# A change to a kernel

A Trainium2 kernel in raw Bass. Each change is traced through the code before it is run; then its result is given, and at the end why.

## The inputs

From the reference program:

~~~python
kernel_name = 'mk_prb_d1_jaxref_r2_206248'
_drawn_inputs = setup_inputs
def setup_inputs(seed: int=0):
    np.random.seed(seed)
    _w = jnp.asarray
    def _L0_attn_setup():
        import jax, jax.numpy as jnp
        import numpy as np
        B, L, E, H = (4, 2048, 512, 16)
        D = E // H
        EPS = 0.0001
        key = jax.random.key(seed)
        k1, k2, k3 = jax.random.split(key, 3)
        x = jax.random.normal(k1, (B, L, E), dtype=jnp.float32)
        W_qkv = jax.random.normal(k2, (E, 3 * E), dtype=jnp.float32) * (1.0 / np.sqrt(E))
        b_qkv = jnp.zeros((3 * E,), dtype=jnp.float32)
        W_out = jax.random.normal(k3, (E, E), dtype=jnp.float32) * (1.0 / np.sqrt(E))
        b_out = jnp.zeros((E,), dtype=jnp.float32)
        return {'x': x, 'W_qkv': W_qkv, 'b_qkv': b_qkv, 'W_out': W_out, 'b_out': b_out}
    _L0_attn_in = _L0_attn_setup()
    def _L0_ffn_setup():
        import jax, jax.numpy as jnp
        import numpy as np
        N_EXPERT_CAPACITY = 2
        key = jax.random.key(seed)
        k1, k2, k3, k4 = jax.random.split(key, 4)
        B, S, D, E, F = (8, 512, 512, 8, 1024)
        x = jax.random.normal(k1, (B, S, D), dtype=jnp.float32)
        choice_w = jax.random.uniform(k2, (E, D), dtype=jnp.float32, minval=-1.0, maxval=1.0) * (1.0 / np.sqrt(D))
        w1 = jax.random.uniform(k3, (E, D, F), dtype=jnp.float32, minval=-1.0, maxval=1.0) * (1.0 / np.sqrt(D))
        w2 = jax.random.uniform(k4, (E, F, D), dtype=jnp.float32, minval=-1.0, maxval=1.0) * (1.0 / np.sqrt(F))
        return {'x': x, 'choice_w': choice_w, 'w1': w1, 'w2': w2}
    _L0_ffn_in = _L0_ffn_setup()
    _d = {'L0_attn_x': _L0_attn_in['x'], 'L0_attn_W_qkv': _L0_attn_in['W_qkv'], 'L0_attn_b_qkv': _L0_attn_in['b_qkv'], 'L0_attn_W_out': _L0_attn_in['W_out'], 'L0_attn_b_out': _L0_attn_in['b_out'], 'L0_ffn_choice_w': _L0_ffn_in['choice_w'], 'L0_ffn_w1': _L0_ffn_in['w1'], 'L0_ffn_w2': _L0_ffn_in['w2']}
    _x0 = _d['L0_attn_x']
    _d['L0_attn_x'] = jax.random.normal(jax.random.fold_in(jax.random.key(seed), 1), (2, 4096, 512), dtype=_x0.dtype)
    del _x0
    return _d
def setup_inputs(seed=0):
    import zlib
    import numpy as np
    out = dict(_drawn_inputs(seed))
    spreads = {'L0_attn_b_qkv': (0.0, 0.1), 'L0_attn_b_out': (0.0, 0.1)}
    factors = {}
    for name, (base, spread) in spreads.items():
        noise = np.random.default_rng([zlib.crc32(name.encode()), seed]).standard_normal(out[name].shape)
        drawn = base * np.exp(spread * noise) if base else spread * noise
        out[name] = jnp.asarray(drawn.astype(out[name].dtype))
    for name, factor in factors.items():
        out[name] = (out[name] * factor).astype(out[name].dtype)
    return out
~~~

## The kernel

This version passes the check below. Parts that the changes do not touch are left out, as marked.

~~~python
from contextlib import ExitStack
import numpy as np
import concourse.bass as bass
from concourse import mybir
ALU = mybir.AluOpType
ACT = mybir.ActivationFunctionType
AX = mybir.AxisListType
F32 = mybir.dt.float32
F32R = mybir.dt.float32r
BF16 = mybir.dt.bfloat16
I32 = mybir.dt.int32
P = 128
B, L, D = 2, 4096, 512
H, HD = 16, 32
E, F = 8, 1024
CAP = L * 2 // E
KD = D // P
G = KD
HPG = P // HD
KF = F // P
BLK = 512
TPB = BLK // P
NBLK = L // BLK
NT = L // P
ROW = D + E
LN_EPS = 1e-5
NORM_EPS = 1e-4
UNITS = B * CAP // BLK
HALVES = CAP // BLK
SLOT_TILES = CAP // P
BITS = 30
VW = P + 2
CON_LOADS = 4 + KD
HALF = D // 2
Q, K, V, O = range(4)
AHEAD, DMA_AHEAD = 1, 16
ROUTE = BITS + 4
C_IDENT, C_BLOCK, C_LOWER, C_IOTA, C_COS, C_SIN, C_EIGHT, C_TILE, C_PCOL, C_HEAD, C_END = np.cumsum(
    [0, P, P, P, P, NT, NT, 8, NT, 1, HPG]).tolist()
def constants():
    p = np.arange(P)
    c = np.zeros((P, C_END), np.float32)
    same = p[:, None] // NT == p[None, :] // NT
    c[:, C_IDENT:C_BLOCK] = np.eye(P)
    c[:, C_BLOCK:C_LOWER] = same
    c[:, C_LOWER:C_IOTA] = same & (p[:, None] < p[None, :])
    c[:, C_IOTA:C_COS] = p[None, :]
    angle = (np.float32(np.pi / 2) * np.arange(L, dtype=np.float32) / np.float32(L)).reshape(NT, P).T
    c[:, C_COS:C_SIN] = np.cos(angle)
# ... lines 50 to 52 left out
    c[:, C_PCOL] = p
    c[:, C_HEAD:C_END] = p[:, None] // HD == np.arange(HPG)[None, :]
    bits = np.zeros((P, NT), np.int32)
    bits[:, :BITS] = 1 << np.arange(BITS - 1, -1, -1)
    return c, bits
class Steps:
    def __init__(self, eng, sem):
        self.eng, self.sem, self.base, self.n, self.outer = eng, sem, 0, 0, []
    def did(self, ins):
        ins.then_inc(self.sem, 1)
        self.n += 1
    def wait(self):
        self.eng.wait_ge(self.sem, self.base + self.n)
    def enter(self, turn, per_turn):
        self.outer.append((self.base, self.n, per_turn))
        self.base, self.n = self.base + self.n + turn * per_turn, 0
    def leave(self, turns):
        base, n, per_turn = self.outer.pop()
        assert self.n == per_turn, f"{self.n} steps in a body of {per_turn}"
        self.base, self.n = base, n + turns * per_turn
def build(nc, x, w_qkv, b_qkv, w_out, b_out, choice_w, w1, w2, consts, bits, out, scratch):
    xf = x.rearrange("b l d -> (b l) d")
    of = out.rearrange("b l d -> (b l) d")
    with ExitStack() as ctx:
        def sem(name):
            return ctx.enter_context(nc.semaphore(name))
        def keep(name, shape, dt=F32):
            return ctx.enter_context(nc.sbuf_tensor(name, shape, dt))
        ps = ctx.enter_context(nc.psum_tensor("ps", [P, 8, 512], F32))
# ... lines 82 to 90 left out
        with ExitStack() as early:
            def sb(name, shape, dt=F32):
                return early.enter_context(nc.sbuf_tensor(name, shape, dt))
# ... lines 94 to 134 left out
        def raw_weights(part):
            return qT[:, part, L // 2:].rearrange("p (k d) -> p k d", k=KD)
        def q_part(pair, par):
            return pair[:, 1, :, :, :].rearrange("p g t c -> p (g t c)")[:, par * D:(par + 1) * D].rearrange(
                "p (g c) -> p g c", g=G)
        with ExitStack() as late:
            def sb(name, shape, dt=F32):
                return late.enter_context(nc.sbuf_tensor(name, shape, dt))
# ... lines 143 to 158 left out
            idx_f = sb("idx_f", [P, 8])
            idx_next = sb("idx_next", [P, B * SLOT_TILES], I32)
            idx = sb("idx", [P, B * SLOT_TILES], I32)
        table_in, con_in = sem("table_in"), sem("con_in")
        w_in = [sem(f"w{part}_in") for part in "qkvo"]
# ... lines 164 to 175 left out
        sums_ready = sem("sums_ready")
        q_hi_ready, q_ready, ctx_done = sem("q_hi_ready"), sem("q_ready"), sem("ctx_done")
        sin_ready, o_raw, o_ready = sem("sin_ready"), sem("o_raw"), sem("o_ready")
        otr_done, oT_hi_ready, oT_ready = sem("otr_done"), sem("oT_hi_ready"), sem("oT_ready")
        out_done, res_ready, fin = sem("out_done"), sem("res_ready"), sem("fin")
        xo_in = [sem(f"xo_in{s}") for s in range(2)]
        out_stored = [sem(f"out_stored{s}") for s in range(2)]
        soft_sub, soft_exp, prob_ready, prob_stored = sem("soft_sub"), sem("soft_exp"), sem("prob_ready"), sem("prob_stored")
        route_dve, route_pe = sem("route_dve"), sem("route_pe")
        rank_out = sem("rank_out")
        w1_in, w2_in = sem("w1_in"), sem("w2_in")
        w1_hi_ready, w1_ready, w2_hi_ready, w2_ready = sem("w1_hi_ready"), sem("w1_ready"), sem("w2_hi_ready"), sem("w2_ready")
        rows_in = [sem(f"rows_in{s}") for s in range(2)]
        list_dve, list_pe, idx_ready, idx_copied = sem("list_dve"), sem("list_pe"), sem("idx_ready"), sem("idx_copied")
        gtr_done, xi_hi_ready, xi_ready = sem("gtr_done"), sem("xi_hi_ready"), sem("xi_ready")
        up_done, silu_done, h_ready = sem("up_done"), sem("silu_done"), sem("h_ready")
        down_done, y_ready = sem("down_done"), sem("y_ready")
        added = [sem(f"added{b}") for b in range(B)]
        block = ctx.enter_context(nc.Block())
        def first(t, n):
            return not isinstance(t, int) or t >= n
        def apart(eng):
            eng.nop(nofuse=True)
        def stage2_steps(eng, step):
            for t in range(2):
                step(t, t % 2)
            with eng.Fori(0, (NT - 4) // 2) as j:
                for s in range(2):
                    step(j * 2 + (2 + s), s)
            for t in range(NT - 2, NT + 2):
                step(t, t % 2)
        @block.sync
        def _(sp):
            for signal in (mm_done, kv_done, vv_ready, q_read, k_read, v_read, lg_read, o_raw, otr_done, out_done, fin, list_pe, idx_ready,
                           silu_done, h_ready, down_done, y_ready):
                sp.sem_inc(signal, AHEAD)
            for signal in (prob_stored, *out_stored):
                sp.sem_inc(signal, DMA_AHEAD)
            def store_normed(j, s):
                sp.wait_ge(xn_ready, j * TPB + (2 * s + 2))
                sp.dma_start(scratch[bass.ds(j * BLK + 2 * s * P, 2 * P), 0:D].rearrange("(t p) d -> p t d", p=P),
                             xn[:, 2 * s:2 * s + 2, :]).then_inc(xn_stored[s], 16)
            def load_x(row):
                sp.dma_start(xq[:, :, :], xf[bass.ds(row, 2 * P), :].rearrange("(t p) d -> p t d", p=P)
                             ).then_inc(x_in, 16)
            def load_weights(part):
                src = w_out if part == O else w_qkv[:, part * D:(part + 1) * D]
                sp.dma_start(raw_weights(part), src.rearrange("(k p) d -> p k d", p=P)).then_inc(w_in[part], 16)
            load_x(0)
            sp.dma_start(xo[:, :, :], xf[2 * P:4 * P, :].rearrange("(t p) d -> p t d", p=P)).then_inc(x_in, 16)
            sp.dma_start(con[:, :], consts).then_inc(table_in, 16)
            sp.dma_start(bit[:, :], bits).then_inc(table_in, 16)
            load_weights(Q)
            load_weights(V)
# ... lines 230 to 242 left out
            def load_w1(e):
                sp.dma_start(w1_raw[:, :, :], w1[bass.ds(e, 1), :, :].rearrange("e (k p) f -> p (e k) f", p=P)
                             ).then_inc(w1_in, 16)
            def load_w2(e):
                sp.dma_start(w2_raw[:, :, :], w2[bass.ds(e, 1), :, :].rearrange("e (k p) d -> p (e k) d", p=P)
                             ).then_inc(w2_in, 16)
            for b in range(B):
# ... lines 250 to 262 left out
                def load_res(t, par):
                    sp.dma_start(xo[:, par, :], xf[bass.ds(b * L + t * P, P), :]).then_inc(xo_in[par], 16)
                for t in range(2):
                    sp.wait_ge(out_stored[t], DMA_AHEAD + b * (NT // 2) * 16)
                    load_res(t, t)
                sp.wait_ge(prob_ready, b + 1)
                sp.dma_start(scratch[bass.ds(b * L, L), D:ROW].rearrange("(t p) e -> p t e", p=P),
                             prob[:, :, :]).then_inc(prob_stored, 16)
                def store_out(t, par):
                    sp.wait_ge(fin, AHEAD + b * NT + t + 1)
                    sp.dma_start(of[bass.ds(b * L + t * P, P), :], xo[:, par, :]).then_inc(out_stored[par], 16)
                with sp.Fori(0, NT // 2 - 1) as j:
                    for par in range(2):
                        store_out(j * 2 + par, par)
                        sp.wait_ge(out_stored[par], DMA_AHEAD + (b * (NT // 2) + j + 1) * 16)
                        load_res(j * 2 + (2 + par), par)
                for par in range(2):
                    store_out(NT - 2 + par, par)
            with sp.Fori(0, E) as e:
                nxt_e = (e + 1) % E
                sp.wait_ge(w1_ready, (e + 1) * KF)
                load_w1(nxt_e)
                sp.wait_ge(w2_ready, (e + 1) * KF)
                load_w2(nxt_e)
            sp.wait_ge(w1_in, 16 * (E + 1))
            sp.wait_ge(w2_in, 16 * (E + 1))
            for s in range(2):
                sp.wait_ge(xn_stored[s], 16 * (B * NBLK + 1))
                sp.wait_ge(out_stored[s], DMA_AHEAD + 16 * B * NT // 2)
            sp.wait_ge(prob_stored, DMA_AHEAD + 16 * B)
            for b in range(B):
                sp.wait_ge(added[b], 16 * E * SLOT_TILES)
        @block.gpsimd
        def _(pool):
            pool.wait_ge(w_hi_ready, 4)
            nc.gpsimd.tensor_tensor(wo_lo[:, :, :], raw_weights(O), wo_hi[:, :, :].bitcast(F32), ALU.subtract
                                    ).then_inc(wo_ready, 1)
            pool.wait_ge(con_in, CON_LOADS * 16)
            with pool.Fori(0, B) as b:
                with pool.Fori(0, NT // 2) as j:
                    for par in range(2):
                        n = b * NT + j * 2 + par
                        pool.wait_ge(xo_in[par], (b * (NT // 2) + j + 1) * 16)
                        nc.gpsimd.tensor_tensor(xo[:, par, :], xo[:, par, :], bo[:, :], ALU.add).then_inc(res_ready, 1)
            def gather(table, col, buf, tt):
                nc.gpsimd.indirect_dma_start(rows[:, buf, tt, :], None, scratch[:, :],
                                             bass.IndirectOffsetOnAxis(ap=table[:, col:col + 1], axis=0)
                                             ).then_inc(rows_in[buf], 16)
            def copy_list():
                nc.gpsimd.tensor_copy(idx[:, :], idx_next[:, :]).then_inc(idx_copied, 1)
            for s in range(2):
                pool.wait_ge(xn_stored[s], 16 * (B * NBLK + 1))
                pool.wait_ge(out_stored[s], DMA_AHEAD + 16 * B * NT // 2)
            pool.wait_ge(prob_stored, DMA_AHEAD + 16 * B)
            pool.wait_ge(idx_ready, AHEAD + 1)
            for tt in range(TPB):
                gather(idx_next, tt, 0, tt)
            pool.wait_ge(idx_ready, AHEAD + B)
            copy_list()
            with pool.Fori(0, E) as e:
                for u in range(UNITS):
                    b = u // HALVES
                    pool.wait_ge(y_ready, AHEAD + e * (UNITS * TPB) + u * TPB)
                    if u == UNITS - 1:
                        pool.wait_ge(idx_ready, AHEAD + e * B + 2 * B)
                    elif u == 0:
                        pool.wait_ge(idx_copied, e + 1)
                    apart(pool)
                    for tt in range(TPB):
                        if u == UNITS - 1:
                            gather(idx_next, tt, 0, tt)
                        else:
                            gather(idx, (u + 1) * TPB + tt, (u + 1) % 2, tt)
                    for tt in range(TPB):
                        pool.wait_ge(y_ready, AHEAD + e * (UNITS * TPB) + (u * TPB + tt + 1))
                        apart(pool)
                        nc.gpsimd.indirect_dma_start(
                            of[:, :], bass.IndirectOffsetOnAxis(ap=idx[:, u * TPB + tt:u * TPB + tt + 1], axis=0),
                            y[:, tt, :], None, compute_op=ALU.add).then_inc(added[b], 16)
                for b in range(B):
                    pool.wait_ge(added[b], (e + 1) * (16 * SLOT_TILES))
                pool.wait_ge(rows_in[0], e * (64 * UNITS // 2) + 64 * (UNITS // 2 + 1))
                apart(pool)
                copy_list()
            pool.wait_ge(rows_in[0], 64 * (E * UNITS // 2 + 1))
        @block.scalar
        def _(act):
            def sqrt(j, s):
                act.wait_ge(var_ready, j * 2 + s + 1)
                nc.scalar.activation(std[:, :], var1[:, :], ACT.Sqrt).then_inc(std_ready, 1)
            def turned_hi(j, t, matmuls, bank=7):
                act.wait_ge(tr_done, j * TPB + t + 1)
                if matmuls is not None:
                    act.wait_ge(mm_done, AHEAD + matmuls)
                nc.scalar.copy(xT_hi[:, :, t * P:(t + 1) * P],
                               ps[:, bank, :].rearrange("p (k c) -> p k c", k=KD)).then_inc(xT_hi_ready, 1)
            sqrt(0, 0)
            sqrt(0, 1)
            for part in (Q, V, K):
                act.wait_ge(w_in[part], 16)
                if part == V:
# ... lines 364 to 366 left out
                if part == Q:
                    for t in range(TPB):
                        turned_hi(0, t, None, 4 + t)
            act.wait_ge(w_in[O], 16)
            nc.scalar.copy(wo_hi[:, :, :], raw_weights(O)).then_inc(w_hi_ready, 1)
# ... lines 372 to 374 left out
                    def q_out(m):
                        act.wait_ge(mm_done, AHEAD + n * 12 + (m + 1))
                        nc.scalar.activation(qT[:, m, bass.ds(i * BLK, BLK)], ps[:, (5, 6, 5, 4)[m], :], ACT.Relu,
                                             bias=bq[:, m:m + 1]).then_inc(q_read, 1)
# ... lines 379 to 389 left out
                def q_hi(t, par):
                    if first(t, 2):
                        act.wait_ge(ctx_done, b * NT + t - 1)
                    nc.scalar.copy(q_part(vv_hi, par), qT[:, :, bass.ds(t * P, P)]).then_inc(q_hi_ready, 1)
# ... lines 394 to 411 left out
            def w1_high(e, m):
                sl = slice(m * P, (m + 1) * P)
                nc.scalar.copy(w1_hi[:, :, sl], w1_raw[:, :, sl]).then_inc(w1_hi_ready, 1)
            def rows_hi(unit, tt):
                act.wait_ge(gtr_done, unit * TPB + tt + 1)
                nc.scalar.copy(xi_hi[:, :, tt * P:(tt + 1) * P],
                               ps[:, 6 + tt % 2, :].rearrange("p (k c) -> p k c", k=KD)).then_inc(xi_hi_ready, 1)
            act.wait_ge(w1_in, 16)
            for m in range(KF):
                w1_high(0, m)
            for tt in range(TPB):
                rows_hi(0, tt)
            with act.Fori(0, E) as e:
                for u in range(UNITS):
                    n = e * UNITS + u
                    for m in range(KF):
                        act.wait_ge(up_done, n * KF + m + 1)
                        act.wait_ge(h_ready, AHEAD + n * KF + max(m - 1, 0))
                        nc.scalar.activation(hf[:, m % 2, :], ps[:, m % 2, :], ACT.Silu).then_inc(silu_done, 1)
                        if u == 0:
                            if m == 0:
                                act.wait_ge(w2_in, (e + 1) * 16)
                                act.wait_ge(down_done, AHEAD + n * TPB)
                            nc.scalar.copy(w2_hi[:, m, :], w2_raw[:, m, :]).then_inc(w2_hi_ready, 1)
                    if u == 0:
                        act.wait_ge(idx_copied, e + 1)
                    else:
                        before = u - 1
                        act.wait_ge(added[before // HALVES],
                                    (e * SLOT_TILES + (before % HALVES + 1) * TPB) * 16)
                    for tt in range(TPB):
                        rows_hi(n + 1, tt)
                        act.wait_ge(down_done, AHEAD + n * TPB + tt + 1)
                        apart(act)
                        nc.scalar.activation(y[:, tt, :], ps[:, 2 + tt % 2, :], ACT.Copy,
                                             scale=rows[:, u % 2, tt, bass.ds(D + e, 1)]).then_inc(y_ready, 1)
                        if u == UNITS - 1:
                            if tt == 0:
                                act.wait_ge(w1_in, e * 16 + 32)
                            for m in (2 * tt, 2 * tt + 1):
                                w1_high(e, m)
        @block.vector
        def _(dve):
            me = Steps(dve, dve_steps)
            def norm_half(j, s, src, loads, reuse):
                dve.wait_ge(x_in, loads * 16)
                for tt in range(2):
                    me.did(nc.vector.bn_stats(stats[:, tt, :], src[:, tt, :]))
                me.wait()
                apart(dve)
                for tt in range(2):
                    me.did(nc.vector.bn_aggr(mv[:, tt, :], stats[:, tt, :]))
                me.wait()
                nc.vector.tensor_scalar(var1[:, :], mv[:, :, 1], LN_EPS, None, ALU.add).then_inc(var_ready, 1)
                dve.wait_ge(std_ready, j * 2 + s + 1)
                me.did(nc.vector.reciprocal(rstd[:, :], std[:, :]))
# ... lines 468 to 482 left out
            def turned_lo(j, t, bank=7):
                dve.wait_ge(xT_hi_ready, j * TPB + t + 1)
                sl = slice(t * P, (t + 1) * P)
                nc.vector.tensor_tensor(xT_lo[:, :, sl], ps[:, bank, :].rearrange("p (k c) -> p k c", k=KD),
                                        xT_hi[:, :, sl].bitcast(F32), ALU.subtract).then_inc(xT_ready, 1)
# ... lines 488 to 506 left out
            N_BLOCK, N_PAIR, N_BATCH, N_EXPERT = 2 * 9 + 2 * TPB, 10, 389, 40
            with dve.Fori(0, B) as b:
# ... lines 509 to 511 left out
                me.wait()
                apart(dve)
                with dve.Fori(0, NBLK) as i:
                    me.enter(i, N_BLOCK)
# ... lines 516 to 518 left out
                    for t in range(TPB):
# ... lines 520 to 529 left out
                        for trig, c in ((0, C_COS), (1, C_SIN)):
                            me.did(nc.vector.tensor_scalar(vv_hi[:, par, :, trig, 0:VW], v,
                                                           con[:, bass.ds(c + i * TPB + t, 1)], None, ALU.mult))
                        me.wait()
                        for trig, c in ((0, C_COS), (1, C_SIN)):
# ... lines 535 to 545 left out
                def softmax_start():
                    me.did(nc.vector.tensor_reduce(top[:, :], logit[:, :, :], AX.X, ALU.max))
                    me.wait()
                    nc.vector.tensor_tensor(logit[:, :, :], logit[:, :, :],
                                            top[:, :].rearrange("p (t e) -> p t e", e=1).to_broadcast([P, NT, E]),
                                            ALU.subtract).then_inc(soft_sub, 1)
                def softmax_end():
# ... lines 553 to 556 left out
                    me.wait()
                    dve.wait_ge(prob_stored, DMA_AHEAD + b * 16)
                    nc.vector.tensor_tensor(prob[:, :, :], logit[:, :, :],
                                            top[:, :].rearrange("p (t e) -> p t e", e=1).to_broadcast([P, NT, E]),
# ... lines 561 to 579 left out
                def q_lo(t, par):
                    dve.wait_ge(q_hi_ready, b * NT + t + 1)
                    nc.vector.tensor_tensor(q_part(vv_lo, par), qT[:, :, bass.ds(t * P, P)],
                                            q_part(vv_hi, par).bitcast(F32), ALU.subtract).then_inc(q_ready, 1)
                q_lo(0, 0)
                softmax_end()
                def search_start():
                    dve.wait_ge(route_pe, b * ROUTE + 1)
                    me.did(nc.vector.tensor_copy(probT[:, :, :].rearrange("p h c -> p (h c)"), ps[:, 7, 0:2 * P]))
                    me.did(nc.vector.memset(thr[:, :], 0))
                    me.wait()
                def count(s):
                    me.did(nc.vector.tensor_tensor(cand[:, :], thr[:, :], bit[:, bass.ds(s, 1)].to_broadcast([P, 2]),
                                                   ALU.bitwise_or))
                    me.wait()
                    for h in range(2):
                        last = nc.vector.tensor_scalar(mark[:, h, :], probT[:, h, :], cand[:, h:h + 1].bitcast(F32),
                                                       None, ALU.is_ge, ALU.add, accum_out=cnt[:, h:h + 1])
                    last.then_inc(route_dve, 1)
                def settle(s):
                    dve.wait_ge(route_pe, b * ROUTE + s + 2)
                    me.did(nc.vector.tensor_scalar(hit[:, :], ps[:, 7, 0:2], float(CAP) - 0.5, None, ALU.is_ge))
                    me.wait()
                    apart(dve)
                    me.did(nc.vector.copy_predicated(thr[:, :], hit[:, :], cand[:, :]))
                    me.wait()
                above, equal = logit[:, :, :].rearrange("p t e -> p (t e)"), probE[:, :, :].rearrange("p e t -> p (e t)")
                above, equal = (a.rearrange("p (h c) -> p h c", h=2) for a in (above, equal))
                def rank_marks():
                    for h in range(2):
                        t_h = thr[:, h:h + 1].bitcast(F32)
                        me.did(nc.vector.tensor_scalar(above[:, h, :], probT[:, h, :], t_h, None, ALU.is_gt, ALU.add,
                                                       accum_out=cnt[:, h:h + 1]))
                        last = nc.vector.tensor_scalar(equal[:, h, :], probT[:, h, :], t_h, None, ALU.is_equal, ALU.add,
                                                       accum_out=cnt[:, 2 + h:3 + h])
                    last.then_inc(route_dve, 1)
# ... lines 616 to 631 left out
                def rank_number():
                    dve.wait_ge(route_pe, b * ROUTE + BITS + 3)
                    me.did(nc.vector.tensor_copy(pre[:, 2:4], ps[:, 7, 0:2]))
                    me.wait()
                    for h in range(2):
                        me.did(nc.vector.tensor_tensor_scan(mark[:, h, :], above[:, h, :], above[:, h, :],
                                                            pre[:, 2 + h:3 + h], ALU.add, ALU.max))
                    me.wait()
                    me.did(nc.vector.tensor_tensor(mark[:, :, :], mark[:, :, :], above, ALU.mult))
                    me.wait()
                    nc.vector.tensor_scalar(mark[:, :, :], mark[:, :, :], -1.0, None, ALU.add).then_inc(route_dve, 1)
                def rank_split():
                    dve.wait_ge(route_pe, b * ROUTE + BITS + 4)
                    rank_i = probT[:, :, :].rearrange("p h c -> p (h c)").bitcast(I32)
                    part_i = mark[:, :, :].rearrange("p h c -> p (h c)").bitcast(I32)
                    nc.vector.tensor_copy(rank_i, ps[:, 7, 0:2 * P]).then_inc(rank_out, 1)
                    dve.wait_ge(rank_out, b + 1)
                    for op, by, dst in ((ALU.bitwise_and, P - 1, rank_lo), (ALU.arith_shift_right, 7, rank_hi)):
                        me.did(nc.vector.tensor_scalar(part_i, rank_i, by, None, op))
                        me.wait()
                        me.did(nc.vector.tensor_copy(dst[:, bass.ds(b, 1), 0:E, :].rearrange("p b e t -> p (b e t)"),
                                                     part_i))
                        me.wait()
                def step(t, par):
# ... lines 656 to 661 left out
                    if not isinstance(t, int) or t < NT:
# ... lines 663 to 668 left out
                        dve.wait_ge(o_raw, AHEAD + b * NT + t + 1)
                        me.did(nc.vector.tensor_scalar(rden[:, :, :], o[:, :, P:P + HPG], NORM_EPS, None, ALU.add))
                        me.wait()
                        me.did(nc.vector.reciprocal(rden[:, :, :], rden[:, :, :]))
# ... lines 673 to 694 left out
                def dve_steps2():
                    for t in range(2):
                        step(t, t % 2)
                    with dve.Fori(0, (NT - 4) // 2) as j:
                        me.enter(j, N_PAIR)
                        for s in range(2):
                            step(j * 2 + (2 + s), s)
                        me.leave((NT - 4) // 2)
                    for t in range(NT - 2, NT + 2):
                        step(t, t % 2)
                dve_steps2()
                rank_split()
                me.leave(B)
            def list_head(e, b, turn):
                r = rank_hi[:, b, bass.ds(e, 1), :].rearrange("p e t -> p t e").to_broadcast([P, NT, 8])
                me.did(nc.vector.tensor_tensor(
                    one_hi[:, :, :], r,
                    con[:, C_EIGHT:C_TILE].rearrange("p (a c) -> p a c", a=1).to_broadcast([P, NT, 8]), ALU.is_equal))
                me.wait()
                dve.wait_ge(list_pe, AHEAD + turn * 4)
                me.did(nc.vector.tensor_tensor(
                    pay[:, :, 0:8], one_hi[:, :, :],
                    con[:, C_TILE:C_PCOL].rearrange("p (t a) -> p t a", a=1).to_broadcast([P, NT, 8]), ALU.mult))
                me.did(nc.vector.tensor_scalar(pay[:, :, 8:16], one_hi[:, :, :], con[:, C_PCOL:C_HEAD], None,
                                               ALU.mult))
            def list_part(e, b, turn, c):
                if c >= 2:
                    dve.wait_ge(list_pe, AHEAD + turn * 4 + c - 1)
                r = rank_lo[:, b, bass.ds(e, 1), c * 8:(c + 1) * 8].rearrange("p e t -> p t e").to_broadcast([P, 8, P])
                nc.vector.tensor_tensor(
                    one_lo[:, c % 2, :, :], r,
                    iota_bf[:, :].rearrange("p (a c) -> p a c", a=1).to_broadcast([P, 8, P]), ALU.is_equal
                ).then_inc(list_dve, 1)
            def list_tail(b, turn, copies):
                dve.wait_ge(list_pe, AHEAD + turn * 4 + 4)
                me.did(nc.vector.tensor_scalar(idx_f[:, :], ps[:, 4, 0:8], float(P), float(b * L), ALU.mult, ALU.add))
                me.wait()
                if copies is not None:
                    dve.wait_ge(idx_copied, copies)
                nc.vector.tensor_tensor(idx_next[:, b * SLOT_TILES:(b + 1) * SLOT_TILES], ps[:, 4, 8:16], idx_f[:, :],
                                        ALU.add).then_inc(idx_ready, 1)
            def w1_low(m, ready):
                dve.wait_ge(w1_hi_ready, ready)
                sl = slice(m * P, (m + 1) * P)
                nc.vector.tensor_tensor(w1_lo[:, :, sl], w1_raw[:, :, sl], w1_hi[:, :, sl].bitcast(F32),
                                        ALU.subtract).then_inc(w1_ready, 1)
            def rows_lo(unit, tt):
                dve.wait_ge(xi_hi_ready, unit * TPB + tt + 1)
                sl = slice(tt * P, (tt + 1) * P)
                nc.vector.tensor_tensor(xi_lo[:, :, sl], ps[:, 6 + tt % 2, :].rearrange("p (k c) -> p k c", k=KD),
                                        xi_hi[:, :, sl].bitcast(F32), ALU.subtract).then_inc(xi_ready, 1)
            for s in range(2):
                dve.wait_ge(out_stored[s], DMA_AHEAD + 16 * B * NT // 2)
                dve.wait_ge(xn_stored[s], 16 * (B * NBLK + 1))
            for b in range(B):
                list_head(0, b, b)
                for c in range(4):
                    list_part(0, b, b, c)
                list_tail(b, b, None)
            for m in range(2):
                w1_low(m, m + 1)
            for tt in range(TPB):
                rows_lo(0, tt)
            for m in range(2, KF):
                w1_low(m, m + 1)
            with dve.Fori(0, E) as e:
                me.enter(e, N_EXPERT)
                for u in range(UNITS):
                    n = e * UNITS + u
                    for m in range(KF):
                        dve.wait_ge(silu_done, AHEAD + n * KF + m + 1)
                        if m == 0:
                            dve.wait_ge(down_done, AHEAD + n * TPB)
                        me.did(nc.vector.tensor_copy(h_hi[:, m, :], hf[:, m % 2, :]))
                        me.wait()
                        nc.vector.tensor_tensor(h_lo[:, m, :], hf[:, m % 2, :], h_hi[:, m, :].bitcast(F32),
                                                ALU.subtract).then_inc(h_ready, 1)
                        if u == 0:
                            dve.wait_ge(w2_hi_ready, e * KF + m + 1)
                            nc.vector.tensor_tensor(w2_lo[:, m, :], w2_raw[:, m, :], w2_hi[:, m, :].bitcast(F32),
                                                    ALU.subtract).then_inc(w2_ready, 1)
                    turn = e * B + (B + u)
                    if u < B:
                        list_head(e + 1, u, turn)
                    for tt in range(TPB):
                        rows_lo(n + 1, tt)
                        if u < B:
                            list_part(e + 1, u, turn, tt)
                        if u == UNITS - 1:
                            for m in (2 * tt, 2 * tt + 1):
                                w1_low(m, e * KF + (KF + m + 1))
                    if u < B:
                        list_tail(u, turn, e + 1)
                me.leave(E)
        @block.tensor
        def _(pe):
            def product(dst, lhs, rhs, start, stop):
                (a_hi, a_lo), (b_hi, b_lo) = lhs, rhs
                nc.tensor.matmul(dst, a_hi, b_hi, start=start, stop=False, skip_group_check=True)
                nc.tensor.matmul(dst, a_hi, b_lo, start=False, stop=False, skip_group_check=True)
                return nc.tensor.matmul(dst, a_lo, b_hi, start=False, stop=stop, skip_group_check=True)
            def pair(ab, *where):
                return tuple(a[where] for a in ab)
            xT, wq, wo = (xT_hi, xT_lo), (wq_hi, wq_lo), (wo_hi, wo_lo)
            al = slice(None)
            def turn_x(j, t, bank=7):
                pe.wait_ge(xn_ready, j * TPB + (t + 1))
                if bank == 7 and not isinstance(j, int):
                    pe.wait_ge(xT_ready, j * TPB + t)
                for k in range(KD):
                    last = nc.tensor.transpose(ps[:, bank, k * P:(k + 1) * P], xn[:, t, k * P:(k + 1) * P], ident)
                last.then_inc(tr_done, 1)
# ... lines 807 to 811 left out
            with pe.Fori(0, B) as b:
# ... lines 813 to 815 left out
                def q_first(half):
                    cols = slice(half * HALF, (half + 1) * HALF)
                    for k in range(KD):
                        last = product(ps[:, 5, cols], pair(wq, al, k, slice(0, P)), pair(xT, al, k, cols),
                                       k == 0, k == KD - 1)
                    if half == 1:
                        last.then_inc(mm_done, 1)
                q_first(0)
                with pe.Fori(0, NBLK) as i:
                    n = b * NBLK + i
                    def kv(t):
                        par = t % 2
                        pe.wait_ge(k_ready, n * TPB + t + 1)
                        pe.wait_ge(vv_ready, AHEAD + n * TPB + t + 1)
                        for g in range(G):
                            cols = slice(g * P, (g + 1) * P)
                            last = product(ps[:, g, 0:2 * VW].rearrange("p (a c) -> p a c", a=2),
                                           pair((k_hi, k_lo), al, par, cols),
                                           pair((vv_hi, vv_lo), al, par, g, al, slice(0, VW)), False, False)
                        last.then_inc(kv_done, 1)
                    pe.wait_ge(xT_ready, (n + 1) * TPB)
                    q_first(1)
                    for m in range(1, KD):
                        if m == 1:
                            pe.wait_ge(lg_read, AHEAD + n * TPB)
                        elif m == 2:
                            pe.wait_ge(q_read, AHEAD + n * KD + 1)
                        else:
                            pe.wait_ge(k_read, AHEAD + n * TPB)
                        for k in range(KD):
                            last = product(ps[:, (5, 6, 5, 4)[m], :], pair(wq, al, k, slice(m * P, (m + 1) * P)),
                                           pair(xT, al, k, al), k == 0, k == KD - 1)
                        last.then_inc(mm_done, 1)
                    for t in range(TPB):
                        tok = slice(t * P, (t + 1) * P)
                        if t == 0:
                            pe.wait_ge(w_ready, 2)
                            pe.wait_ge(q_read, AHEAD + n * KD + 3)
                        else:
                            pe.wait_ge(v_read, AHEAD + n * TPB + t)
                            pe.wait_ge(lg_read, AHEAD + n * TPB + t)
                        for bank, cols in ((5, slice(2 * D, 2 * D + HALF)), (6, slice(2 * D + HALF, 3 * D + E))):
                            for k in range(KD):
                                last = product(ps[:, bank, 0:cols.stop - cols.start], pair(xT, al, k, tok),
                                               pair(wq, al, k, cols), k == 0, k == KD - 1)
                        last.then_inc(mm_done, 1)
                        if t in (0, TPB - 1):
                            turn_x(n + 1, t)
                        if t == 0:
                            pe.wait_ge(w_ready, 3)
                            pe.wait_ge(wo_ready, 1)
                            pe.wait_ge(q_read, AHEAD + n * KD + 4)
                        else:
                            pe.wait_ge(k_read, AHEAD + n * TPB + t)
                        for k in range(KD):
                            last = product(ps[:, 4, :], pair(xT, al, k, tok), pair(wq, al, k, slice(D, 2 * D)),
                                           k == 0, k == KD - 1)
                        last.then_inc(mm_done, 1)
# ... lines 874 to 881 left out
                def exchange(k):
                    pe.wait_ge(route_dve, b * ROUTE + k + 1)
                def step(t, par):
# ... lines 885 to 908 left out
                    if first(t, 2):
                        pe.wait_ge(oT_ready, b * NT + t - 1)
                        pe.wait_ge(fin, AHEAD + b * NT + t - 2)
                        for k in range(KD):
                            last = product(ps[:, 4 + par, :], pair((k_hi, k_lo), al, par, slice(k * P, (k + 1) * P)),
                                           pair(wo, al, k, al), k == 0, k == KD - 1)
                        last.then_inc(out_done, 1)
# ... lines 916 to 933 left out
                pe.wait_ge(rank_out, b + 1)
            def make_list(turn, c):
                if c == 0:
                    pe.wait_ge(idx_ready, AHEAD + turn)
                pe.wait_ge(list_dve, turn * 4 + (c + 1))
                for j in range(8):
                    last = nc.tensor.matmul(ps[:, 4, 0:16], one_lo[:, c % 2, j, :], pay[:, c * 8 + j, :],
                                            start=(c == 0 and j == 0), stop=(c == 3 and j == 7),
                                            skip_group_check=True)
                last.then_inc(list_pe, 1)
            def turn_rows(buf, loaded, before, tt):
                pe.wait_ge(rows_in[buf], loaded)
                if before is not None:
                    pe.wait_ge(xi_ready, before)
                for k in range(KD):
                    last = nc.tensor.transpose(ps[:, 6 + tt % 2, k * P:(k + 1) * P],
                                               rows[:, buf, tt, k * P:(k + 1) * P], ident)
                last.then_inc(gtr_done, 1)
            for b in range(B):
                for c in range(4):
                    make_list(b, c)
            for tt in range(TPB):
                turn_rows(0, 64, tt - 1 if tt >= 2 else None, tt)
            xi, w1s, w2s, hs = (xi_hi, xi_lo), (w1_hi, w1_lo), (w2_hi, w2_lo), (h_hi, h_lo)
            with pe.Fori(0, E) as e:
                for u in range(UNITS):
                    n = e * UNITS + u
                    pe.wait_ge(xi_ready, (n + 1) * TPB)
                    for m in range(KF):
                        if u == 0:
                            pe.wait_ge(w1_ready, e * KF + (m + 1))
                        pe.wait_ge(silu_done, AHEAD + n * KF + max(m - 1, 0))
                        for k in range(KD):
                            last = product(ps[:, m % 2, :], pair(w1s, al, k, slice(m * P, (m + 1) * P)),
                                           pair(xi, al, k, al), k == 0, k == KD - 1)
                        last.then_inc(up_done, 1)
                    for tt in range(TPB):
                        turn_rows((u + 1) % 2, e * 128 + ((u + 1) // 2 + 1) * 64, (n + 1) * TPB + (tt - 1), tt)
                        pe.wait_ge(y_ready, AHEAD + n * TPB + max(tt - 1, 0))
                        for k in range(KF):
                            if tt == 0:
                                pe.wait_ge(h_ready, AHEAD + n * KF + (k + 1))
                                if u == 0:
                                    pe.wait_ge(w2_ready, e * KF + (k + 1))
                            last = product(ps[:, 2 + tt % 2, :], pair(hs, al, k, slice(tt * P, (tt + 1) * P)),
                                           pair(w2s, al, k, al), k == 0, k == KF - 1)
                        last.then_inc(down_done, 1)
                        if u < B:
                            make_list(e * B + (B + u), tt)
_INS = ['L0_attn_x', 'L0_attn_W_qkv', 'L0_attn_b_qkv', 'L0_attn_W_out', 'L0_attn_b_out', 'L0_ffn_choice_w',
        'L0_ffn_w1', 'L0_ffn_w2']
def kernel(**inputs):
    import concourse.bacc as bacc
    from concourse.bass_utils import run_bass_kernel_spmd as run
    nc = bacc.Bacc("TRN2", target_bir_lowering=False, num_devices=1)
    arrays, args = {}, []
    table, bits = constants()
    for name, a in [(n, np.ascontiguousarray(inputs[n])) for n in _INS] + [("consts", table), ("bits", bits)]:
        arrays[f"in_{name}_dram"] = a
        args.append(nc.dram_tensor(f"in_{name}_dram", a.shape, mybir.dt.from_np(a.dtype), kind="ExternalInput").ap())
    args.append(nc.dram_tensor("out_0_dram", (B, L, D), F32, kind="ExternalOutput").ap())
    args.append(nc.dram_tensor("normed_rows", (B * L, ROW), F32, kind="Internal").ap())
    build(nc, *args)
    r = run(nc, [arrays], core_ids=[0])
    return r.results[0]["out_0_dram"]
~~~

## The check

Each version is built for the chip and then run in the instruction-level simulator with its race detector on. The run must end, and the outputs must be finite and agree with the reference within bounds. A version can fail by a data race, a semaphore race, a deadlock, NaN or inf, wrong values, a read of memory that it has not written, or a refusal by the build. The simulator fills memory that was never written with NaN and refuses most reads of bytes that still belong to an earlier tile.

## Change 1, to the kernel above

~~~diff
--- before.py
+++ after.py
@@ -190,7 +190,7 @@
         gtr_done, xi_hi_ready, xi_ready = sem("gtr_done"), sem("xi_hi_ready"), sem("xi_ready")
         up_done, silu_done, h_ready = sem("up_done"), sem("silu_done"), sem("h_ready")
         down_done, y_ready = sem("down_done"), sem("y_ready")
-        added = [sem(f"added{b}") for b in range(B)]
+        added, expert_added = [sem(f"added{b}") for b in range(B)], sem("expert_added")
         block = ctx.enter_context(nc.Block())
         def first(t, n):
             return not isinstance(t, int) or t >= n
@@ -207,7 +207,7 @@
         @block.sync
         def _(sp):
             for signal in (mm_done, kv_done, vv_ready, q_read, k_read, v_read, lg_read, o_raw, otr_done, out_done, fin, list_pe, idx_ready,
-                           silu_done, h_ready, down_done, y_ready):
+                           silu_done, h_ready, down_done, y_ready, expert_added):
                 sp.sem_inc(signal, AHEAD)
             for signal in (prob_stored, *out_stored):
                 sp.sem_inc(signal, DMA_AHEAD)
@@ -308,42 +308,44 @@
                 nc.gpsimd.indirect_dma_start(rows[:, buf, tt, :], None, scratch[:, :],
                                              bass.IndirectOffsetOnAxis(ap=table[:, col:col + 1], axis=0)
                                              ).then_inc(rows_in[buf], 16)
-            def copy_list():
-                nc.gpsimd.tensor_copy(idx[:, :], idx_next[:, :]).then_inc(idx_copied, 1)
+            def copy_list(b):
+                cols = slice(b * SLOT_TILES, (b + 1) * SLOT_TILES)
+                nc.gpsimd.tensor_copy(idx[:, cols], idx_next[:, cols]).then_inc(idx_copied, 1)
             for s in range(2):
                 pool.wait_ge(xn_stored[s], 16 * (B * NBLK + 1))
                 pool.wait_ge(out_stored[s], DMA_AHEAD + 16 * B * NT // 2)
             pool.wait_ge(prob_stored, DMA_AHEAD + 16 * B)
             pool.wait_ge(idx_ready, AHEAD + 1)
+            copy_list(0)
             for tt in range(TPB):
                 gather(idx_next, tt, 0, tt)
-            pool.wait_ge(idx_ready, AHEAD + B)
-            copy_list()
             with pool.Fori(0, E) as e:
                 for u in range(UNITS):
                     b = u // HALVES
                     pool.wait_ge(y_ready, AHEAD + e * (UNITS * TPB) + u * TPB)
-                    if u == UNITS - 1:
-                        pool.wait_ge(idx_ready, AHEAD + e * B + 2 * B)
-                    elif u == 0:
-                        pool.wait_ge(idx_copied, e + 1)
+                    if u % HALVES == 0:
+                        pool.wait_ge(idx_copied, e * B + (b + 1))
+                    if u == 1:
+                        pool.wait_ge(idx_ready, AHEAD + e * B + 2)
+                        apart(pool)
+                        copy_list(1)
+                    elif u == UNITS - 1:
+                        pool.wait_ge(idx_ready, AHEAD + e * B + 3)
+                        pool.wait_ge(added[0], (e + 1) * (16 * SLOT_TILES))
+                        apart(pool)
+                        copy_list(0)
                     apart(pool)
                     for tt in range(TPB):
-                        if u == UNITS - 1:
-                            gather(idx_next, tt, 0, tt)
-                        else:
-                            gather(idx, (u + 1) * TPB + tt, (u + 1) % 2, tt)
+                        col = ((u + 1) % UNITS) * TPB + tt
+                        gather(idx_next, col, (u + 1) % 2, tt)
                     for tt in range(TPB):
                         pool.wait_ge(y_ready, AHEAD + e * (UNITS * TPB) + (u * TPB + tt + 1))
                         apart(pool)
                         nc.gpsimd.indirect_dma_start(
                             of[:, :], bass.IndirectOffsetOnAxis(ap=idx[:, u * TPB + tt:u * TPB + tt + 1], axis=0),
                             y[:, tt, :], None, compute_op=ALU.add).then_inc(added[b], 16)
-                for b in range(B):
-                    pool.wait_ge(added[b], (e + 1) * (16 * SLOT_TILES))
-                pool.wait_ge(rows_in[0], e * (64 * UNITS // 2) + 64 * (UNITS // 2 + 1))
-                apart(pool)
-                copy_list()
+                pool.wait_ge(added[B - 1], (e + 1) * (16 * SLOT_TILES))
+                pool.sem_inc(expert_added, 1)
             pool.wait_ge(rows_in[0], 64 * (E * UNITS // 2 + 1))
         @block.scalar
         def _(act):
@@ -434,7 +436,7 @@
                                 act.wait_ge(down_done, AHEAD + n * TPB)
                             nc.scalar.copy(w2_hi[:, m, :], w2_raw[:, m, :]).then_inc(w2_hi_ready, 1)
                     if u == 0:
-                        act.wait_ge(idx_copied, e + 1)
+                        act.wait_ge(expert_added, AHEAD + e)
                     else:
                         before = u - 1
                         act.wait_ge(added[before // HALVES],
@@ -746,11 +748,10 @@
             for s in range(2):
                 dve.wait_ge(out_stored[s], DMA_AHEAD + 16 * B * NT // 2)
                 dve.wait_ge(xn_stored[s], 16 * (B * NBLK + 1))
-            for b in range(B):
-                list_head(0, b, b)
-                for c in range(4):
-                    list_part(0, b, b, c)
-                list_tail(b, b, None)
+            list_head(0, 0, 0)
+            for c in range(4):
+                list_part(0, 0, 0, c)
+            list_tail(0, 0, None)
             for m in range(2):
                 w1_low(m, m + 1)
             for tt in range(TPB):
@@ -773,18 +774,19 @@
                             dve.wait_ge(w2_hi_ready, e * KF + m + 1)
                             nc.vector.tensor_tensor(w2_lo[:, m, :], w2_raw[:, m, :], w2_hi[:, m, :].bitcast(F32),
                                                     ALU.subtract).then_inc(w2_ready, 1)
-                    turn = e * B + (B + u)
-                    if u < B:
-                        list_head(e + 1, u, turn)
+                    made, of_b, turn = u % HALVES == 0, (u // HALVES + 1) % B, e * B + (u // HALVES + 1)
+                    of_e = e + 1 if of_b == 0 else e
+                    if made:
+                        list_head(of_e, of_b, turn)
                     for tt in range(TPB):
                         rows_lo(n + 1, tt)
-                        if u < B:
-                            list_part(e + 1, u, turn, tt)
+                        if made:
+                            list_part(of_e, of_b, turn, tt)
                         if u == UNITS - 1:
                             for m in (2 * tt, 2 * tt + 1):
                                 w1_low(m, e * KF + (KF + m + 1))
-                    if u < B:
-                        list_tail(u, turn, e + 1)
+                    if made:
+                        list_tail(of_b, turn, e * B + 1)
                 me.leave(E)
         @block.tensor
         def _(pe):
@@ -949,9 +951,8 @@
                     last = nc.tensor.transpose(ps[:, 6 + tt % 2, k * P:(k + 1) * P],
                                                rows[:, buf, tt, k * P:(k + 1) * P], ident)
                 last.then_inc(gtr_done, 1)
-            for b in range(B):
-                for c in range(4):
-                    make_list(b, c)
+            for c in range(4):
+                make_list(0, c)
             for tt in range(TPB):
                 turn_rows(0, 64, tt - 1 if tt >= 2 else None, tt)
             xi, w1s, w2s, hs = (xi_hi, xi_lo), (w1_hi, w1_lo), (w2_hi, w2_lo), (h_hi, h_lo)
@@ -978,8 +979,8 @@
                             last = product(ps[:, 2 + tt % 2, :], pair(hs, al, k, slice(tt * P, (tt + 1) * P)),
                                            pair(w2s, al, k, al), k == 0, k == KF - 1)
                         last.then_inc(down_done, 1)
-                        if u < B:
-                            make_list(e * B + (B + u), tt)
+                        if u % HALVES == 0:
+                            make_list(e * B + (u // HALVES + 1), tt)
 _INS = ['L0_attn_x', 'L0_attn_W_qkv', 'L0_attn_b_qkv', 'L0_attn_W_out', 'L0_attn_b_out', 'L0_ffn_choice_w',
         'L0_ffn_w1', 'L0_ffn_w2']
 def kernel(**inputs):
~~~

### Trace

1. The hunks, in order, with B=2, E=8, TPB=4, CAP=1024, UNITS=4, HALVES=2, SLOT_TILES=8, AHEAD=1.
 - Semaphore `expert_added` is created, and sync presets it to 1.
 - Pool: `copy_list(b)` copies 8 columns of `idx_next` to `idx`. The prologue copies only list 0. All gathers index `idx_next`. Copies move to u=1 (b=1) and u=3 (b=0). The end-of-expert waits on `added[0]` and `rows_in[0]` go, and `sem_inc(expert_added, 1)` comes in.
 - Scalar: at u=0 the wait on `idx_copied` becomes one on `expert_added`.
 - Vector: one prologue list. In the loop, lists are made at u=0 (b=1, expert e) and u=2 (b=0, expert e+1), and `list_tail` waits `e * B + 1`.
 - Tensor: `make_list` (PSUM bank 4) follows the same numbering.

2. Turn numbers. The prologue list is turn 0. Expert e makes turn 2e+1 at u=0 and 2e+2 at u=2: 1, 2 for e=0; 7, 8 for e=3; 15, 16 for e=7. Tensor uses `e * B + (u // HALVES + 1)`, the same values. `make_list` at c=0 waits `idx_ready` at 1+turn, which means lists 0..turn-1 are finished, so bank 4 is free. `list_head` waits `list_pe` at 1+4*turn, which frees `pay` and both `one_lo` slots. The numbering agrees.

3. Do vector's step counts still fit `N_EXPERT` = 40? There are 4*8 `h_hi` copies, plus two lists of 3 (`list_head`) + 1 (`list_tail`): 32+8 = 40. The prologue count is kept dynamically in `me.n`, so dropping one list there only lowers the base. No assert fires.

4. Expert index. At u=2 with e=7, `of_e` is 8. Allocation and fill of that extra rank entry are in omitted lines, but the old loop already read entry 8 for both batches through `list_head(e + 1, u, turn)`; the new one reads it only for batch 0. No new bytes are read there.

5. Values of `idx_copied`. The prologue copy gives 1; expert e gives 2e+2 at u=1 and 2e+3 at u=3. Pool waits 2e+1 at u=0 and 2e+2 at u=2. For e=0 those are 1 and 2; for e=7, 15 and 16. Each is the copy that supplies the columns scattered next: 0..7 at u=0,1 and 8..15 at u=2,3. The scatter index reads are therefore behind a completion wait, as the Trainium skill's GPSIMD page asks where Pool instructions follow each other across cores.

6. Is `idx_next` filled before each gather? The prologue waits `idx_ready` at 2 and takes columns 0..3. At u=0, columns 4..7 belong to that same list. At u=1 pool waits 1+2e+2, list 2e+1, and takes 8..11; at u=2, 12..15 of the same list. At u=3 it waits 1+2e+3, list 2e+2, and `(u + 1) % UNITS` yields columns 0..3 for the next expert. Every column is written first.

7. The removed `rows_in[0]` wait used to prove gathers had finished reading `idx_next` before it was overwritten. What proves it now? Vector rewrites columns 0..7 in `list_tail` at u=2 of expert e. The last gathers there are u=3 of e-1 and u=0 of e. The latter increments `rows_in[1]`; tensor's `turn_rows` at u=0 waits e*128+64, then `gtr_done` goes to scalar, `xi_hi_ready` to vector's `rows_lo` at u=0, earlier in vector's order. The former is met the same way through `rows_in[0]` at e*128+64, which is (e-1)*128+192. For e=0 the prologue `turn_rows(0, 64, ...)` serves.

8. Columns 8..15 are rewritten at u=0 of e+1. Their gathers, u=1 and u=2 of e, are matched by `rows_in[0]` at e*128+128 and `rows_in[1]` at e*128+128, both upstream of vector's `rows_lo` in expert e. The copy out of those columns counts 2e+2, below the 2e+3 that `list_tail` awaits at e+1. At u=2 it awaits 2e+1, exactly the latest copy of columns 0..7. `rows_lo` and `dve.wait_ge(idx_copied, copies)` close both sides.

9. Can a copy overwrite `idx` under a scatter still reading it? `copy_list(0)` at u=3 follows `pool.wait_ge(added[0], (e + 1) * (16 * SLOT_TILES))`: 8 scatters of 16, that is 128 per expert. `copy_list(1)` at u=1 writes columns 8..15, last read in the previous expert and covered by that expert's `added[B - 1]` wait. In-flight scatters at u=1 read columns 0..7, other bytes.

10. Accumulating scatters of two experts may hit the same output rows; the Trainium skill's DMA page warns that an accumulate beside another access of the same bytes loses one. Batch 0 of e+1 starts after pool's `added[0]` wait at u=3 of e; batch 1 after the `added[1]` wait ending e. With e=7 the totals are 1024 each, what sync awaits at the end.

11. `y` reuse. Scalar at u=0 of e waits `expert_added` at 1+e: 1, then 2 after expert 0, 8 at e=7. Pool's increment follows its wait for all `added[1]` scatters, u=3's included. Is the increment unsafe because it is sequencer-only? The PSUM page's objection concerns increments behind engine work not yet complete; here the sequencer has itself awaited the DMA count. Could pool's first increment replace sync's preset? It needs expert 0's `y`, which scalar writes only after passing the wait at 1. No substitution occurs.

12. `rows_in` without pool's wait: a new batch for rows[0] at u=1 waits `y_ready` for unit 0, whose results lie past the transposes that awaited the previous batch in full. Two batches never share the count.

13. Deadlock. Pool at u=1 needs vector's list from u=0, which needs unit 1's rows (gathered at u=0) and unit 0's down products and `y`. Scalar's `y` there needs only `expert_added` from the previous expert. Pool at u=3 needs the list from u=2, whose rows were gathered at u=2, and scatters already issued. Vector's awaited copies come from the prologue or the previous expert. No cycle forms, and e=0 starts on the prologue copy.

14. Operand legality: the copies are int32 SBUF slices on Pool over the same partitions, and the gather tables are one-column slices of an int32 SBUF tensor as before. Bank 4 stays apart from 0..3, 6 and 7 in the loop.

15. The riskiest new access is vector's rewrite of `idx_next` while gathers may still read it; `pe.wait_ge(rows_in[buf], loaded)`, carried to vector by `dve.wait_ge(xi_hi_ready, ...)`, orders it. Next is scalar's rewrite of `y`, ordered by `expert_added`. No fault was found, so the forecast is a pass, with a small remainder for the builder's treatment of `pool.sem_inc` in a loop.

Verdict before the run: it passes the check (chance of passing: 88 in 100).

### Result

The version passed the check. It also gave the right result on a Trainium2 chip.

## Why change 1 passed

A near version failed with a data race:

~~~text
RaceCondition: Single-core race (core 0)
READ(idx) without proper synchronization with prior op WRITE(idx) which is Pool instruction #71, but this READ is only synchronized with Pool instructions through #70.
Prior Instruction I-390 :  PL TensorCopy wait:S[idx_ready]>=2 out=[dt.int32@idx_set:[[16, 128], [1, 8]]] in=[dt.int32@idx_next_set:[[16, 128], [1, 8]]]  update:S[idx_copied]++1
[cut]
~~~

From that version to this one (the hunks that bear on the fault; 6 others are left out):

~~~diff
--- before.py
+++ after.py
@@ -324,4 +324,6 @@
                     b = u // HALVES
                     pool.wait_ge(y_ready, AHEAD + e * (UNITS * TPB) + u * TPB)
+                    if u % HALVES == 0:
+                        pool.wait_ge(idx_copied, e * B + (b + 1))
                     if u == 1:
                         pool.wait_ge(idx_ready, AHEAD + e * B + 2)
~~~

The place most easily broken is the scatter's read of `idx` after Pool's own `copy_list`. The prologue `copy_list(0)` writes columns 0..7, and the scatters at u=0 and u=1 of expert 0 use them as offsets. The order is kept by `if u % HALVES == 0:` with `pool.wait_ge(idx_copied, e * B + (b + 1))`: 1 and 2 at e=0, 15 and 16 at e=7, each the count of the copy that fills the next eight columns.

The near version lacked those two lines. Its message names the write: Pool instruction #71, I-390, a TensorCopy of 8 columns waiting `S[idx_ready]>=2`, which is the prologue copy (`AHEAD + 1`). The read was synchronized only through #70; it is cut off, so it is likely the first scatter at u=0. Program order on Pool did not count as order.

The message asks for synchronization between the two Pool instructions, and this agrees with the GPSIMD page of the Trainium skill: consecutive Pool instructions are no barrier between Q7 cores, so a wait that covers the producer or an explicit drain is needed between them. The kernel before the change had `pool.wait_ge(idx_copied, e + 1)` at u=0; the near version kept nothing in its place. The near version on a chip: not run.

The trace in hindsight. Step 5 decided it: it recounted `idx_copied` and closed the copy-to-scatter order, the one the near version broke. Step 13 is false in "needs only `expert_added` from the previous expert": scalar's `y` at u=0 also waits `gtr_done` in `rows_hi` and `down_done` at `AHEAD + n * TPB + tt + 1`. The first needs unit 1's rows, gathered at u=0; the second needs unit 0's rows, gathered earlier, in the prologue or at u=3 of the previous expert. Neither waits for Pool at u=1, so no cycle follows. Step 15 ranked the `idx_next` rewrite riskiest; the near run broke at `idx` instead, which step 5 had closed. Step 4 rested partly on left-out lines for the rank entry at 8. The pass settles the doubt over `pool.sem_inc` in a loop, in the simulator and on the chip.

To carry over. When a change moves or splits a Pool copy that fills the offsets of a later indirect DMA issued from Pool, check that before the DMA Pool has a wait that covers the copy, such as one on the copy's own semaphore at the count of that copy, or an explicit drain, because Pool program order does not supply the order.
